# A change to a kernel

A Trainium2 kernel in raw Bass. Each change is traced through the code before it is run; then its result is given, and at the end why.

## The inputs

From the reference program:

~~~python
kernel_name = 'mk_decoder_postln_d2_seqx_r4_151b4e'
~~~

The reference program's inputs, by name, type and shape:

~~~text
x: float32 [16, 128, 512]
ctx_2048: float32 [16, 128, 512]
L0_attn_wq_down: float32 [512, 192]
L0_attn_q_norm_w: float32 [192]
L0_attn_wq_up: float32 [192, 2048]
L0_attn_wq_rope: float32 [192, 1024]
L0_attn_wkv_down: float32 [512, 128]
L0_attn_kv_norm_w: float32 [128]
L0_attn_wkv_up: float32 [128, 4096]
L0_attn_wk_rope: float32 [512, 64]
L0_attn_wo: float32 [2048, 512]
L0_xattn_W_q: float32 [128, 512]
L0_xattn_W_kv: float32 [128, 1024]
L0_xattn_W_out: float32 [512, 128]
L0_xattn_b_out: float32 [128]
L0_ffn_in_gamma: float32 [512]
L0_ffn_in_beta: float32 [512]
L0_ffn_agg_w: float32 [512, 512]
L0_ffn_agg_b: float32 [512]
L0_ffn_pn_gamma: float32 [512]
L0_ffn_pn_beta: float32 [512]
L0_ffn_d1_w: float32 [512, 2048]
L0_ffn_d1_b: float32 [2048]
L0_ffn_d2_w: float32 [2048, 512]
L0_ffn_d2_b: float32 [512]
L0_ffn_bc_w: float32 [512, 512]
L0_ffn_bc_b: float32 [512]
L0_ffn_gate_w: float32 [512, 512]
L0_ffn_gate_b: float32 [512]
L0_ffn_out_gamma: float32 [512]
L0_ffn_out_beta: float32 [512]
L1_attn_Wq: float32 [512, 512]
L1_attn_bq: float32 [512]
L1_attn_Wk: float32 [512, 512]
L1_attn_bk: float32 [512]
L1_attn_Wv: float32 [512, 512]
L1_attn_bv: float32 [512]
L1_attn_Wo: float32 [512, 512]
L1_attn_bo: float32 [512]
L1_xattn_w: float32 [512]
L1_xattn_u: float32 [512]
L1_ffn_w1: float32 [2048, 512]
L1_ffn_w2: float32 [512, 2048]
~~~

## The kernel

This version passes the check below. Parts that the changes do not touch are left out, as marked.

~~~python
from contextlib import ExitStack
import concourse.bass as bass
from concourse import mybir
F32 = mybir.dt.float32
F32R = mybir.dt.float32r
BF16 = mybir.dt.bfloat16
ACT = mybir.ActivationFunctionType
ALU = mybir.AluOpType
X = mybir.AxisListType.X
B, T, D = 16, 128, 512
NC = D // 128
H0, QR, KVR, DN, DR = 16, 192, 128, 128, 64
# ... lines 13 to 16 left out
class Bank:
    def __init__(self, ctx, nc, name, uses, shared=None):
        self.t = shared.t if shared else ctx.enter_context(nc.psum_tensor(name, [128, 512], F32))
        self.filled = ctx.enter_context(nc.semaphore(name + "_filled"))
        self.drained = ctx.enter_context(nc.semaphore(name + "_drained"))
        self.order = {u: n for n, (u, _) in enumerate(uses)}
        self.before = {}
# ... lines 24 to 27 left out
        self.after = {u: self.before[u] + parts for u, parts in uses}
# ... lines 29 to 35 left out
class Steps:
    def __init__(self, ctx, nc, name, steps):
        self.sem = ctx.enter_context(nc.semaphore(name))
# ... lines 39 to 50 left out
def wait_apart(eng, sem, value, tick):
    eng.wait_ge(sem, value)
    eng.sem_inc(tick, 1)
def reciprocal_deviation(pool, moments, at, steps, b, var, rstd, power, eps, tick, one="eps", two="rstd"):
    wait_apart(pool, moments, at, tick)
# ... lines 56 to 58 left out
def layer0_attention(nc, dram):
    with ExitStack() as ctx:
        def sb(name, shape, dt=F32):
            return ctx.enter_context(nc.sbuf_tensor(name, shape, dt))
        def sem(name):
            return ctx.enter_context(nc.semaphore(name))
        ident = sb("ident", [128, 128])
# ... lines 66 to 84 left out
        with ExitStack() as prep:
# ... lines 86 to 88 left out
            wo = prep.enter_context(nc.sbuf_tensor("wo", [128, H0, D], F32))
            fold = [prep.enter_context(nc.psum_tensor(f"fold{i}", [128, 512], F32)) for i in range(8)]
            a_in = prep.enter_context(nc.semaphore("absorb_inputs_loaded"))
            vo_in = prep.enter_context(nc.semaphore("output_inputs_loaded"))
            folded = prep.enter_context(nc.semaphore("fold_filled"))
            kept = prep.enter_context(nc.semaphore("fold_drained"))
# ... lines 95 to 97 left out
            def _(sp):
# ... lines 99 to 102 left out
                sp.dma_start(wo[:], dram["wo0"]).then_inc(vo_in, 16)
# ... lines 104 to 110 left out
            def _(pool):
                pool.memset(ident[:], 0.0).then_inc(made, 1)
# ... lines 113 to 115 left out
                pool.affine_select(out=ident[:], in_=ident[:], compare_op=ALU.not_equal, fill=1.0, base=0,
# ... lines 117 to 120 left out
            def _(pe):
# ... lines 122 to 129 left out
                for h in range(H0):
                    pe.wait_ge(kept, h + 1)
                    pe.matmul(fold[h % 8][:], wvT[:, h, :], wo[:, h, :], start=True, stop=True).then_inc(folded, 1)
# ... lines 133 to 261 left out
        def _(pe):
            def first(b):
                return isinstance(b, int) and b == 0
            def attn(b, s, ended):
                if s == XT:
                    pe.wait_ge(x_in, b * 16 + 16)
                    pe.wait_ge(at.drained, at.empty(b, "x"))
                    for c in range(NC):
                        mm = pe.transpose(at.t[:, c * 128:(c + 1) * 128], xin[:, c * 128:(c + 1) * 128], ident[:])
# ... lines 271 to 278 left out
                if s == CT:
# ... lines 280 to 282 left out
                    for c in range(2):
                        pe.transpose(at.t[0:QC, c * 128:(c + 1) * 128], lat[:, c * QC:(c + 1) * QC], ident[:])
                    pe.transpose(at.t[:, 256:384], kvc[:], ident[:])
                    pe.transpose(at.t[:, 384:512], kr[:], ident[:]).then_inc(at.filled, 1)
# ... lines 287 to 320 left out
                if s in PT:
# ... lines 322 to 326 left out
                    for j in range(4):
                        mm = pe.transpose(at.t[:, j * 128:(j + 1) * 128], pa[:, g % 2, j * 128:(j + 1) * 128], ident[:])
# ... lines 329 to 371 left out
            def turn(b, t):
# ... lines 373 to 375 left out
                for m in range(4):
                    mm = pe.transpose(bank.t[:, m * 128:(m + 1) * 128], px[:, t % 4, m * 128:(m + 1) * 128], ident[:])
# ... lines 378 to 732 left out
            def slots(before, b, ahead):
                for t in range(TX):
                    if t + 1 < TX and b is not None:
                        norm(b, t + 1)
                    if t + 1 == TX and ahead is not None:
                        norm(ahead, 0)
                    if t == YB_SUM and before is not None:
                        finish(before)
                    if ahead is not None:
                        attn(ahead, t)
            slots(None, None, 0)
            slots(None, 0, 1)
            with pool.Fori(1, B - 1) as b:
                slots(b - 1, b, b + 1)
            slots(B - 2, B - 1, None)
            finish(B - 1)
MAGIC = 12582912.0
HID = 2048
# ... lines 751 to 757 stand in the diff
        d1 = sb("d1", [128, NC, HID])
        d2 = sb("d2", [128, NH, D])
        sq_w = sb("square_weight", [128, NC, D])
        small = {n: sb(n, [B, D]) for n in ("ing", "inb", "aggb", "png", "pnb", "d2b", "bcb")}
        d1b = sb("d1b", [B, HID])
        th = sb("th", [B, D])
        tb = sb("tb", [B, D])
        t = sb("t", [B, D])
        tT = sb("tT", [128, NC, B])
        h = sb("h", [B, HID])
        hT = sb("hT", [128, NH, B])
        st = sb("st", [B, 8])
        rs = sb("rs", [B, 1])
        power = sb("powerb", [B, 1])
        ones = sb("ones", [128, 128])
        ws = sb("ws", [128, HID])
        ws2 = sb("ws2", [128, HID])
        dg2 = sb("dg2", [128, 128])
        wb = sb("wb", [128, HID], BF16)
        dg = sb("dg", [128, D])
        wsum = sb("wsum", [128, 4])
# ... lines 779 to 785 stand in the diff
            pool_s = Steps(c, nc, "first_gpsimd", "power ones eps rstd")
            pe_s = Steps(c, nc, "first_tensor", "t agg")
            tp = c.enter_context(nc.psum_tensor("tp", [128, 512], F32))
            ps = c.enter_context(nc.psum_tensor("ps", [128, 512], F32))
            block = c.enter_context(nc.Block())
            @block.sync
            def _(sp):
# ... lines 793 to 804 stand in the diff
                pool.memset(ones[:], 1.0).then_inc(*pool_s.did("ones"))
                pool.wait_ge(dve_s.sem, dve_s.at(0, "moments"))
                pool.tensor_scalar(rs[:], st[:, 7:8], 1e-6, 1.0, ALU.add, ALU.mult).then_inc(*pool_s.did("eps"))
                pool.wait_ge(pool_s.sem, pool_s.at(0, "eps"))
# ... lines 809 to 815 stand in the diff
                dve.wait_ge(pool_s.sem, pool_s.at(0, "rstd"))
                dve.tensor_scalar(t[:], th[:], st[:, 6:7], rs[:, 0:1], ALU.subtract, ALU.mult)\
                    .then_inc(*dve_s.did("normed"))
                dve.wait_ge(dve_s.sem, dve_s.at(0, "normed"))
                dve.tensor_tensor(t[:], t[:], small["ing"][:], ALU.mult).then_inc(*dve_s.did("scaled"))
                dve.wait_ge(dve_s.sem, dve_s.at(0, "scaled"))
                dve.tensor_tensor(t[:], t[:], small["inb"][:], ALU.add).then_inc(*dve_s.did("t"))
                dve.wait_ge(pe_s.sem, pe_s.at(0, "agg"))
                dve.tensor_tensor(th[:], ps[0:B, :], small["aggb"][:], ALU.add).then_inc(*dve_s.did("th"))
            @block.scalar
            def _(act):
                act.wait_ge(pe_s.sem, pe_s.at(0, "t"))
                act.activation(tT[:].rearrange("p c m -> p (c m)"), tp[:, 0:NC * B], ACT.Copy)\
                    .then_inc(*act_s.did("tT"))
            @block.tensor
            def _(pe):
                pe.wait_ge(dve_s.sem, dve_s.at(0, "t"))
                for n in range(NC):
# ... lines 834 to 839 stand in the diff
        with ExitStack() as c:
            act_s = Steps(c, nc, "steps_scalar", "g0 g1 w1b g2 w2b g3")
            dve_s = Steps(c, nc, "steps_vector", "stats moments normed scaled t biased "
                          "sum1 mean1 inv1 a10 a11 a12 a13 shift1 diag1 sum2 mean2 inv2 a2 shift2 diag2")
            pool_s = Steps(c, nc, "steps_gpsimd", "eps rstd")
            pe_tick = c.enter_context(nc.semaphore("tensor_waits"))
            w1_in = c.enter_context(nc.semaphore("w1_rows_loaded"))
            w2_in = c.enter_context(nc.semaphore("w2_rows_loaded"))
            start = c.enter_context(nc.semaphore("staging_free"))
            tt = Bank(c, nc, "tt", [("t", 1)])
            ht = Bank(c, nc, "ht", [(f"h{n}", 1) for n in range(4)])
            hb = [Bank(c, nc, "ha", [("h0", 1), ("h2", 1)]), Bank(c, nc, "hb", [("h1", 1), ("h3", 1)])]
            dy = Bank(c, nc, "dy", [("y", 1)])
            tw = Bank(c, nc, "tw", [(f"a{n}", 1) for n in range(4)] + [(f"b{n}", 1) for n in range(4)])
            ts = Bank(c, nc, "ts", [("a", 1), ("b", 1)])
            banks = [tt, ht, *hb, dy, tw, ts]
            twb = tw.t[:].bitcast(BF16)[:, 0:512]
# ... lines 857 to 862 stand in the diff
                                 dram["w1"][bass.ds(k, 1)].rearrange("o p j n -> (o p) j n")).then_inc(w1_in, 16)
                    sp.dma_start(ws2[:], dram["w2"][bass.ds(k, 1)].rearrange("o p n -> (o p) n")).then_inc(w2_in, 16)
            @block.gpsimd
            def _(pool):
                with pool.Fori(0, K_STEPS) as k:
                    reciprocal_deviation(pool, dve_s.sem, dve_s.at(k, "moments"), pool_s, k, st[:, 7:8], rs[:],
                                         power[:], 1e-6, tick)
            @block.vector
            def _(dve):
# ... lines 872 to 878 stand in the diff
                    cols = slice(n * D, (n + 1) * D)
                    dve.wait_ge(dve_s.sem, dve_s.at(k, "biased"))
                    dve.tensor_tensor(h[:, cols], bank.t[0:B, :], d1b[:, cols], ALU.add).then_inc(bank.drained, 1)
                with dve.Fori(0, K_STEPS) as k:
                    dve.wait_ge(dy.drained, k * 1 + START)
                    dve.bn_stats(st[:, 0:6], th[:]).then_inc(*dve_s.did("stats"))
                    wait_apart(dve, dve_s.sem, dve_s.at(k, "stats"), tick2)
                    dve.bn_aggr(st[:, 6:8], st[:, 0:6]).then_inc(*dve_s.did("moments"))
                    dve.wait_ge(pool_s.sem, pool_s.at(k, "rstd"))
                    dve.tensor_scalar(t[:], th[:], st[:, 6:7], rs[:, 0:1], ALU.subtract, ALU.mult)\
                        .then_inc(*dve_s.did("normed"))
                    dve.wait_ge(dve_s.sem, dve_s.at(k, "normed"))
                    dve.tensor_tensor(t[:], t[:], small["png"][:], ALU.mult).then_inc(*dve_s.did("scaled"))
                    dve.wait_ge(dve_s.sem, dve_s.at(k, "scaled"))
                    dve.tensor_tensor(t[:], t[:], small["pnb"][:], ALU.add).then_inc(*dve_s.did("t"))
                    dve.tensor_tensor(tb[:], th[:], small["d2b"][:], ALU.add).then_inc(*dve_s.did("biased"))
                    dve.wait_ge(w1_in, k * 16 + 16)
                    rows = ws[:].rearrange("p (j n) -> p j n", j=4)
# ... lines 897 to 907 left out
                    dve.tensor_tensor(dg[:].rearrange("p (j n) -> p j n", j=4), spread(ident[:], 4),
# ... lines 909 to 924 left out
                    dve.tensor_scalar(dg2[:], ident[:], wscale[:, 0:1], None, ALU.mult).then_inc(*dve_s.did("diag2"))
                    hidden(k, 2)
                    for j in range(4):
                        dve.wait_ge(tw.filled, tw.full(k, f"a{j}"))
                        dve.tensor_copy(W["w1q"][:, :, bass.ds(k * 512 + j * 128, 128)],
# ... lines 930 to 934 left out
            def _(act):
# ... lines 936 to 943 left out
                with act.Fori(0, K_STEPS) as k:
# ... lines 945 to 955 left out
                    act.activation(W["s1"][:, bass.ds(k * 512, 512)], ts.t[:], ACT.Copy).then_inc(ts.drained, 1)
# ... lines 957 to 960 left out
                    for n in range(4):
                        act.wait_ge(tw.filled, tw.full(k, f"b{n}"))
                        act.activation(W["w2q"][:, 4 * n:4 * n + 4, bass.ds(k * 128, 128)],
                                       twb.rearrange("p (c n) -> p c n", c=4), ACT.Copy).then_inc(tw.drained, 1)
                    act.wait_ge(ts.filled, ts.full(k, "b"))
                    act.activation(W["s2"][:, bass.ds(k * 128, 128)], ts.t[:, 0:128], ACT.Copy).then_inc(ts.drained, 1)
                    turned(k, 3)
                    act.wait_ge(ts.drained, ts.read(k, "b"))
                    act.sem_inc(start, 1)
            @block.tensor
            def _(pe):
                def up(k, n):
                    bank = hb[n % 2]
                    pe.wait_ge(bank.drained, bank.empty(k, f"h{n}"))
                    for c_ in range(NC):
                        mm = pe.matmul(bank.t[0:B, :], tT[:, c_, :], d1[:, c_, n * D:(n + 1) * D],
                                       start=(c_ == 0), stop=(c_ == NC - 1))
                    mm.then_inc(bank.filled, 1)
                def down(k, n):
                    pe.wait_ge(act_s.sem, act_s.at(k, f"g{n}"))
                    wait_apart(pe, ht.drained, ht.empty(k, f"h{n}"), pe_tick)
                    for j in range(4):
                        mm = pe.transpose(ht.t[:, j * B:(j + 1) * B], h[:, (4 * n + j) * 128:(4 * n + j + 1) * 128],
                                          ident[0:B, 0:B])
                    mm.then_inc(ht.filled, 1)
                    pe.wait_ge(ht.drained, ht.read(k, f"h{n}"))
# ... lines 987 to 992 stand in the diff
                        mm.then_inc(dy.filled, 1)
                def ternary(k, which, view):
                    for n in range(4):
                        pe.wait_ge(tw.drained, tw.empty(k, f"{which}{n}"))
# ... lines 997 to 1003 stand in the diff
                    for n in range(NC):
                        mm = pe.transpose(tt.t[:, n * B:(n + 1) * B], t[:, n * 128:(n + 1) * 128], ident[0:B, 0:B])
                    mm.then_inc(tt.filled, 1)
                    pe.wait_ge(tt.drained, tt.read(k, "t"))
                    up(k, 0)
                    up(k, 1)
                    down(k, 0)
                    up(k, 2)
                    down(k, 1)
                    pe.wait_ge(act_s.sem, act_s.at(k, "w1b"))
                    ternary(k, "a", lambda n, j: wb[:, n * D + j * 128:n * D + (j + 1) * 128])
                    pe.wait_ge(dve_s.sem, dve_s.at(k, "diag1"))
                    pe.wait_ge(ts.drained, ts.empty(k, "a"))
                    pe.matmul(ts.t[:], ones[:], dg[:], start=True, stop=True).then_inc(ts.filled, 1)
                    up(k, 3)
                    down(k, 2)
                    pe.wait_ge(act_s.sem, act_s.at(k, "w2b"))
                    ternary(k, "b", lambda n, j: wb[:, (4 * n + j) * 128:(4 * n + j + 1) * 128])
# ... lines 1022 to 1025 left out
        with ExitStack() as c:
            steps = Steps(c, nc, "last_steps", "turned tT bc summed halved")
            bc_in = c.enter_context(nc.semaphore("bc_loaded"))
            out = c.enter_context(nc.semaphore("half_broadcast_stored"))
# ... lines 1030 to 1034 left out
            def _(sp):
                sp.dma_start(sq_w[:], dram["bc"]).then_inc(bc_in, 16)
                sp.wait_ge(steps.sem, steps.at(0, "halved"))
                sp.dma_start(dram["hb"], t[:]).then_inc(out, 16)
                sp.wait_ge(out, 16)
            @block.tensor
            def _(pe):
                for n in range(NC):
                    mm = pe.transpose(tp[:, n * B:(n + 1) * B], th[:, n * 128:(n + 1) * 128], ident[0:B, 0:B])
                mm.then_inc(*order["turned"])
                pe.wait_ge(bc_in, 16)
                pe.wait_ge(steps.sem, steps.at(0, "tT"))
                for n in range(NC):
                    mm = pe.matmul(ps[0:B, :], tT[:, n, :], sq_w[:, n, :], start=(n == 0), stop=(n == NC - 1))
                mm.then_inc(*order["bc"])
            @block.vector
            def _(dve):
                dve.wait_ge(steps.sem, steps.at(0, "turned"))
                dve.tensor_copy(tT[:].rearrange("p c m -> p (c m)"), tp[:, 0:NC * B]).then_inc(*order["tT"])
                dve.wait_ge(steps.sem, steps.at(0, "bc"))
                dve.tensor_tensor(t[:], ps[0:B, :], small["bcb"][:], ALU.add).then_inc(*order["summed"])
# ... lines 1056 to 1069 stand in the diff
        power = sb("power2", [128, 1])
        wreset = sb("wreset", [128, NC, T])
        reset = sb("reset", [128, NC, T])
        x2 = sb("x2t", [128, D])
        hb = sb("hbt", [128, D])
        xT = sb("xTt", [128, NC, 128])
        tg = sb("tg", [128, D])
        r3 = sb("r3", [128, D])
        st = sb("st3", [128, 8])
        rs = sb("rs3", [128, 1])
        st4 = sb("st4", [128, 8])
        rs4 = sb("rs4", [128, 1])
        x3b = sb("x3b", [128, D])
        r4 = sb("r4", [128, D])
        x3T = sb("x3Tt", [128, NC, 128])
        qT = sb("qT1", [128, 4, 128])
        kT = sb("kT1", [128, 4, 128])
        v = sb("v1", [128, D])
# ... lines 1088 to 1106 left out
        r5 = sb("r5", [128, D])
        x5 = sb("x5", [128, D])
        st5 = sb("st5", [128, 8])
        rs5 = sb("rs5", [128, 1])
        sc = sb("sc", [128, 8])
        tq = sb("tq", [128, D])
        hmax = sb("hmax", [128, 4])
        xq = sb("xq", [128, D], BF16)
        xqT = sb("xqT", [128, NC, 128], BF16)
        h = sb("h1", [128, HID])
        hq = sb("hq", [128, HID], BF16)
        hqT = sb("hqT", [128, NH, 128], BF16)
        e = Bank(ctx, nc, "e", [("x2T", 1), ("gate", 1)])
        f = [Bank(ctx, nc, "f0", [("x3T", 1), ("s0", 1), ("p0", 1), ("o", 1), ("y", 1)]),
             Bank(ctx, nc, "f1", [("q", 1), ("s1", 1), ("p1", 1)]),
             Bank(ctx, nc, "f2", [("k", 1), ("s2", 1), ("p2", 1)]),
             Bank(ctx, nc, "f3", [("v", 1), ("s3", 1), ("p3", 1)])]
        kv = Bank(ctx, nc, "kv", [("kT", 1), ("vT", 1)])
        g = [Bank(ctx, nc, "g0", [("wkv", 1), ("h0", 1), ("h2", 1), ("t0", 1), ("t2", 1), ("y", 1)]),
             Bank(ctx, nc, "g1", [("xq", 1), ("h1", 1), ("h3", 1), ("t1", 1), ("t3", 1)])]
        weights_in = sem("second_weights_loaded")
        set_up = sem("recurrence_tables_made")
        x2_in, hb_in, cx_in, stored = sem("x2_loaded"), sem("half_broadcast_loaded"), sem("ctx2_loaded"), sem("out_stored")
        D1_ = Steps(ctx, nc, "stage1_vector", "gsum mixed stats moments normed x2sum stats3 moments3 x3")
        A1 = Steps(ctx, nc, "stage1_scalar", "tanh")
        P1 = Steps(ctx, nc, "stage1_gpsimd", "epsf rstdf og ob eps3 rstd3")
        D2 = Steps(ctx, nc, "stage2_vector", "max0 max1 max2 max3 inv0 inv1 inv2 inv3 stats moments x4")
        A2 = Steps(ctx, nc, "stage2_scalar", "exp0 exp1 exp2 exp3")
        P2 = Steps(ctx, nc, "stage2_gpsimd", "x3b norm0 norm1 norm2 norm3 eps rstd")
        D3 = Steps(ctx, nc, "stage3_vector", "on no a e a2 e2 e2v p q ap num aq den inv y")
        A3 = Steps(ctx, nc, "stage3_scalar", "x4r expo expn")
        P3 = Steps(ctx, nc, "stage3_gpsimd", "uk before wo ev")
        D4 = Steps(ctx, nc, "stage4_vector", "stats moments x5 amax clip inv127 s127 m127 round bound "
                   "hm0 hm1 hm2 hm3 hmax hclip hinv hs127 hm127 hround0 hbound0 hround1 hbound1 scaled stats6 moments6 out")
        A4 = Steps(ctx, nc, "stage4_scalar", "xq g0 g1 g2 g3 hq0 hq1")
        P4 = Steps(ctx, nc, "stage4_gpsimd", "eps rstd eps6 rstd6")
        SLOTS = 9
        def pipeline(eng, stages):
            def iteration(i):
                for s in range(SLOTS):
                    for lead, stage in stages:
                        if not isinstance(i, int) or 0 <= i + lead < B:
                            stage(i + lead, s)
            for i in range(-4, 0):
                iteration(i)
            with eng.Fori(0, B - 4) as i:
                iteration(i)
            for i in range(B - 4, B):
                iteration(i)
        def first(b):
            return isinstance(b, int) and b == 0
        block = ctx.enter_context(nc.Block())
        def row(name, b):
# ... lines 1160 to 1171 stand in the diff
                sp.dma_start(tile[:], dram[n]).then_inc(weights_in, 16)
            def next_x2(b, s):
                if s == 1 and not (isinstance(b, int) and b == B - 1):
                    sp.wait_ge(D1_.sem, D1_.at(b, "x2sum"))
                    sp.wait_ge(x2_in, b * 16 + 16)
                    sp.dma_start(x2[:], row("x2", b + 1)).then_inc(x2_in, 16)
                    sp.wait_ge(hb_in, b * 16 + 16)
                    sp.dma_start(hb[:], dram["hb"][bass.ds(b + 1, 1), :].to_broadcast([128, D])).then_inc(hb_in, 16)
            def next_ctx(b, s):
                if s == 1 and not (isinstance(b, int) and b == B - 1):
                    sp.wait_ge(kv.filled, kv.full(b, "vT"))
                    sp.wait_ge(cx_in, b * 16 + 16)
                    sp.dma_start(cx[:], row("ctx", b + 1)).then_inc(cx_in, 16)
            def store(b, s):
                if s == 8:
                    sp.wait_ge(D4.sem, D4.at(b, "out"))
                    sp.dma_start(row("out", b), r5[:]).then_inc(stored, 16)
            pipeline(sp, ((0, store), (1, next_ctx), (3, next_x2)))
            sp.wait_ge(stored, B * 16 + START)
        @block.tensor
        def _(pe):
            def turn(bank, use, b, src, to=None):
# ... lines 1194 to 1196 left out
                for c in range(4):
                    mm = pe.transpose(dst[:, c * 128:(c + 1) * 128], src[:, c * 128:(c + 1) * 128],
                                      identb[:] if half else ident[:])
                mm.then_inc(bank.filled, 1)
            def stage1(b, s):
# ... lines 1202 to 1204 left out
                if s == 6:
                    pe.wait_ge(e.drained, e.read(b, "x2T"))
                    for c in range(NC):
                        mm = pe.matmul(e.t[:], xT[:, c, :], gate[:, c, :], start=(c == 0), stop=(c == NC - 1))
                    mm.then_inc(e.filled, 1)
            def stage2a(b, s):
# ... lines 1211 to 1213 left out
                if s == 5:
                    pe.wait_ge(f[0].drained, f[0].read(b, "x3T"))
                    for bank, use, w in ((f[1], "q", wq), (f[2], "k", wk)):
# ... lines 1217 to 1223 left out
                    for c in range(NC):
                        mm = pe.matmul(f[3].t[:], x3T[:, c, :], wv[:, c, :], start=(c == 0), stop=(c == NC - 1))
# ... lines 1226 to 1230 left out
                        pe.wait_ge(f[j].drained, f[j].empty(b, f"s{j}"))
                        r = slice(j * D1, (j + 1) * D1)
                        for m in range(4):
                            mm = pe.matmul(f[j].t[:, m * 128:(m + 1) * 128], qT[r, m, :], kT[r, m, :], start=True, stop=True)
                        mm.then_inc(f[j].filled, 1)
            def stage2b(b, s):
                if s in (0, 1):
                    for j in (2 * s, 2 * s + 1):
                        pe.wait_ge(P2.sem, P2.at(b, f"norm{j}"))
                        turn(f[j], f"p{j}", b, p[:, j, :])
                if s == 1:
                    pe.wait_ge(f[0].drained, f[0].empty(b, "o"))
                    for j in range(4):
                        pe.wait_ge(f[j].drained, f[j].read(b, f"p{j}"))
                        for m in range(4):
                            n = (4 * m + j) * D1
                            mm = pe.matmul(f[0].t[j * D1:(j + 1) * D1, m * 128:(m + 1) * 128], v[:, n:n + D1],
                                           pT[:, j, m * 128:(m + 1) * 128], start=True, stop=True)
                    mm.then_inc(f[0].filled, 1)
                if s == 2:
                    pe.wait_ge(f[0].drained, f[0].read(b, "o"))
                    for c in range(NC):
                        mm = pe.matmul(f[0].t[:], oT[:, c, :], wo[:, c, :], start=(c == 0), stop=(c == NC - 1))
                    mm.then_inc(f[0].filled, 1)
            def stage3(b, s):
                if s == 0:
                    pe.wait_ge(D2.sem, D2.at(b, "x4"))
                    turn(kv, "kT", b, x4[:])
                if s == 1:
                    pe.wait_ge(cx_in, b * 16 + 16)
                    turn(kv, "vT", b, cx[:])
            def stage4(b, s):
                if s == 0:
                    pe.wait_ge(D3.sem, D3.at(b, "y"))
                    turn(g[0], "wkv", b, no[:])
                if s == 2:
                    pe.wait_ge(A4.sem, A4.at(b, "xq"))
                    turn(g[1], "xq", b, xq[:])
                if s in (3, 4):
                    if s == 3:
                        pe.wait_ge(g[1].drained, g[1].read(b, "xq"))
                    for n in (2 * s - 6, 2 * s - 5):
                        bank = g[n % 2]
                        pe.wait_ge(bank.drained, bank.empty(b, f"h{n}"))
                        for c in range(NC):
                            mm = pe.matmul(bank.t[:], xqT[:, c, :], W["w1q"][:, c, n * D:(n + 1) * D],
                                           start=(c == 0), stop=(c == NC - 1))
                        mm.then_inc(bank.filled, 1)
                if s == 6:
                    for n in range(4):
                        pe.wait_ge(A4.sem, A4.at(b, f"hq{n // 2}"))
                        turn(g[n % 2], f"t{n}", b, hq[:, n * D:(n + 1) * D])
                if s == 7:
                    pe.wait_ge(g[1].drained, g[1].read(b, "t3"))
                    pe.wait_ge(g[0].drained, g[0].empty(b, "y"))
# ... lines 1286 to 1292 stand in the diff
            def drain(bank, use, b, out, **kw):
                act.wait_ge(bank.filled, bank.full(b, use))
                src = bank.t[:].bitcast(BF16)[:, 0:D] if out.dtype == BF16 else bank.t[:]
                act.activation(out, src, ACT.Copy, **kw).then_inc(bank.drained, 1)
            def flat(t):
                return t.rearrange("p c m -> p (c m)")
            def stage1(b, s):
                if s == 5:
                    drain(e, "x2T", b, flat(xT[:]))
                if s == 6:
                    act.wait_ge(e.drained, e.read(b, "gate"))
                    act.activation(tg[:], tg[:], ACT.Tanh, scale=0.5).then_inc(*A1.did("tanh"))
            def stage2a(b, s):
                if s == 4:
                    drain(f[0], "x3T", b, flat(x3T[:]))
                if s == 5:
                    drain(f[3], "v", b, v[:])
                if s == 7:
                    for j in range(4):
# ... lines 1312 to 1342 left out
                if s == 6:
                    for n in range(2):
                        act.wait_ge(D4.sem, D4.at(b, f"hbound{n}"))
                        act.activation(hq[:, n * HID // 2:(n + 1) * HID // 2], h[:, n * HID // 2:(n + 1) * HID // 2], ACT.Copy,
                                       bias=-MAGIC).then_inc(*A4.did(f"hq{n}"))
                    for n in (0, 2):
                        drain(g[0], f"t{n}", b, flat(hqT[:, 4 * n:4 * n + 4, :]))
            pipeline(act, ((0, stage4), (1, stage3), (2, stage2b), (3, stage2a), (4, stage1)))
        @block.gpsimd
        def _(pool):
            cst = Steps(ctx, nc, "constants_gpsimd", "power causal reset w z mask r resets")
            pool.memset(power[:], -0.5).then_inc(*cst.did("power"))
            pool.memset(causal[:], 0.0).then_inc(*cst.did("causal"))
            pool.memset(reset[:], 0.0).then_inc(*cst.did("reset"))
            pool.memset(on[:, 0:1], 0.0).then_inc(*cst.did("w"))
            pool.memset(pn[:, 0:1], 0.0)
            pool.memset(qn[:, 0:1], 0.0).then_inc(*cst.did("z"))
            pool.wait_ge(cst.sem, cst.at(0, "z"))
# ... lines 1361 to 1367 stand in the diff
            pool.wait_ge(cst.sem, cst.at(0, "resets"))
            pool.sem_inc(set_up, 1)
            def stage1(b, s):
                if s == 7:
                    reciprocal_deviation(pool, D1_.sem, D1_.at(b, "moments"), P1, b, st[:, 7:8], rs[:], power[:], 1e-6,
                                         tick, "epsf", "rstdf")
                if s == 8:
                    pool.wait_ge(D1_.sem, D1_.at(b, "normed"))
                    pool.tensor_tensor(r3[:], r3[:], rows["og"][:], ALU.mult).then_inc(*P1.did("og"))
                    pool.wait_ge(P1.sem, P1.at(b, "og"))
                    pool.tensor_tensor(r3[:], r3[:], rows["ob"][:], ALU.add).then_inc(*P1.did("ob"))
            def stage1b(b, s):
                if s == 1:
                    reciprocal_deviation(pool, D1_.sem, D1_.at(b, "moments3"), P1, b, st[:, 7:8], rs[:], power[:], 1e-5,
                                         tick, "eps3", "rstd3")
            def stage2a(b, s):
                if s == 4:
                    pool.wait_ge(D1_.sem, D1_.at(b, "x3"))
# ... lines 1386 to 1388 left out
                if s == 7:
                    for j in range(4):
                        wait_apart(pool, D2.sem, D2.at(b, f"inv{j}"), tick)
# ... lines 1392 to 1395 left out
            def stage2b(b, s):
                if s == 2:
                    reciprocal_deviation(pool, D2.sem, D2.at(b, "moments"), P2, b, st4[:, 7:8], rs4[:], power[:], 1e-5,
                                         tick)
            def stage3(b, s):
# ... lines 1401 to 1405 left out
                if s == 1:
# ... lines 1407 to 1409 left out
                    pool.wait_ge(P3.sem, P3.at(b, "before"))
                    pool.tensor_tensor(a2[:, 0, :].rearrange("p (c t) -> p c t", c=NC),
                                       ob_[:].rearrange("p (c t) -> p c t", c=NC),
                                       cols["ww"][:].rearrange("p (c o) -> p c o", o=1).to_broadcast([128, NC, T]),
                                       ALU.add).then_inc(*P3.did("wo"))
                if s == 3:
                    pool.wait_ge(A3.sem, A3.at(b, "expo"))
                    pool.tensor_tensor(uk[:], ae[:, 1, :], vv[:], ALU.mult).then_inc(*P3.did("ev"))
            def stage4(b, s):
                if s == 0:
                    reciprocal_deviation(pool, D4.sem, D4.at(b, "moments"), P4, b, st5[:, 7:8], rs5[:], power[:], 1e-5,
                                         tick, "eps", "rstd")
                if s == 7:
                    reciprocal_deviation(pool, D4.sem, D4.at(b, "moments6"), P4, b, st5[:, 7:8], rs5[:], power[:], 1e-5,
                                         tick, "eps6", "rstd6")
            pipeline(pool, ((0, stage4), (1, stage3), (2, stage2b), (3, stage1b), (3, stage2a), (4, stage1)))
        @block.vector
        def _(dve):
# ... lines 1428 to 1434 stand in the diff
            def each(ap):
                return ap.rearrange("p (c o) -> p c o", o=1).to_broadcast([128, 4, 128])
            def moments(steps, b, tile, stats, one, two):
                dve.bn_stats(stats[:, 0:6], tile).then_inc(*steps.did(one))
                wait_apart(dve, steps.sem, steps.at(b, one), tick2)
                dve.bn_aggr(stats[:, 6:8], stats[:, 0:6]).then_inc(*steps.did(two))
            def after(steps, b, step):
                dve.wait_ge(steps.sem, steps.at(b, step))
            def stage1(b, s):
                if s == 6:
                    dve.wait_ge(e.filled, e.full(b, "gate"))
                    dve.tensor_tensor(tg[:], e.t[:], rows["gb"][:], ALU.add).then_inc(e.drained, 1)
                if s == 7:
                    dve.wait_ge(A1.sem, A1.at(b, "tanh"))
                    dve.wait_ge(hb_in, b * 16 + 16)
                    if not first(b):
                        dve.wait_ge(f[0].filled, f[0].full(b - 1, "x3T"))
                        dve.wait_ge(P2.sem, P2.at(b - 1, "x3b"))
# ... lines 1453 to 1503 left out
            def stage3(b, s):
# ... lines 1505 to 1511 left out
                if s == 2:
                    dve.wait_ge(P3.sem, P3.at(b, "before"))
# ... lines 1514 to 1519 left out
                    dve.wait_ge(P3.sem, P3.at(b, "wo"))
# ... lines 1521 to 1544 left out
            def stage4(b, s):
# ... lines 1546 to 1578 left out
                if s in (3, 4):
                    for n in (2 * s - 6, 2 * s - 5):
                        bank = g[n % 2]
                        dve.wait_ge(bank.filled, bank.full(b, f"h{n}"))
                        dve.scalar_tensor_tensor(h[:, n * D:(n + 1) * D], bank.t[:], sc[:, 3:4],
                                                 W["s1"][:, n * D:(n + 1) * D], ALU.mult, ALU.mult).then_inc(bank.drained, 1)
# ... lines 1585 to 1597 left out
                                        g[1].t[:].bitcast(BF16)[:, 0:D]).then_inc(g[1].drained, 1)
                if s == 7:
                    dve.wait_ge(g[0].filled, g[0].full(b, "y"))
                    dve.wait_ge(stored, b * 16 + START)
                    dve.scalar_tensor_tensor(r5[:], g[0].t[:], sc[:, 7:8], W["s2"][:], ALU.mult, ALU.mult)\
                        .then_inc(g[0].drained, 1)
                    dve.wait_ge(g[0].drained, g[0].read(b, "y"))
                    dve.tensor_tensor(r5[:], r5[:], x5[:], ALU.add).then_inc(*D4.did("scaled"))
                    after(D4, b, "scaled")
                    moments(D4, b, r5[:], st5, "stats6", "moments6")
                if s == 8:
                    dve.wait_ge(P4.sem, P4.at(b, "rstd6"))
                    dve.tensor_scalar(r5[:], r5[:], st5[:, 6:7], rs5[:, 0:1], ALU.subtract, ALU.mult).then_inc(*D4.did("out"))
            pipeline(dve, ((0, stage4), (1, stage3), (2, stage2b), (3, stage1b), (3, stage2a), (4, stage1)))
def build(nc, dram):
    layer0_attention(nc, dram)
    with ExitStack() as ctx:
        def sb(name, shape, dt=F32):
# ... lines 1616 to 1621 stand in the diff
        tick2 = ctx.enter_context(nc.semaphore("vector_waits2"))
        with ExitStack() as c:
            made = c.enter_context(nc.semaphore("identities_made"))
            block = c.enter_context(nc.Block())
            @block.gpsimd
            def _(pool):
                pool.memset(ident[:], 0.0).then_inc(made, 1)
                pool.memset(identb[:], 0.0).then_inc(made, 1)
                pool.wait_ge(made, 2)
# ... lines 1631 to 1638 stand in the diff
    rows = lambda w: np.ascontiguousarray(w.reshape(-1, 128, w.shape[1]).transpose(1, 0, 2))
    up = a["L0_attn_wkv_up"].reshape(KVR, H0, DN + 128)
    freq = np.float32(1.0) / np.float32(10000.0) ** (np.arange(0, DR, 2, dtype=np.float32) / np.float32(DR))
    angle = np.outer(np.arange(T, dtype=np.float32), freq)
    scale = np.float32(1.0) / np.sqrt(np.float32(DN + DR))
    cos, sin = np.cos(angle), np.sin(angle)
    out = {
        "x": a["x"], "ctx": a["ctx_2048"],
        "wd": rows(np.concatenate([a["L0_attn_wq_down"], a["L0_attn_wkv_down"], a["L0_attn_wk_rope"]], axis=1)),
        "wqT": a["L0_attn_wq_up"].reshape(QR, H0, DN).transpose(2, 1, 0),
        "wkT": up[:, :, :DN].transpose(2, 1, 0),
        "wvT": up[:, :, DN:].transpose(2, 1, 0),
        "wo0": a["L0_attn_wo"].reshape(H0, 128, D).transpose(1, 0, 2),
        "wqr": a["L0_attn_wq_rope"].reshape(2, QC, H0 * DR).transpose(1, 0, 2),
        "qnw": a["L0_attn_q_norm_w"].reshape(2, QC).T,
        "kvnw": a["L0_attn_kv_norm_w"].reshape(KVR, 1),
        "cosk": cos, "sink": sin,
        "cosq": np.tile(np.repeat((cos * scale).T, 2, axis=0), (2, 1)),
# ... lines 1657 to 1663 left out
    out.update({
# ... lines 1665 to 1668 left out
        "agg": rows(a["L0_ffn_agg_w"]), "bc": rows(a["L0_ffn_bc_w"]), "gate": rows(a["L0_ffn_gate_w"]),
        "d1": rows(a["L0_ffn_d1_w"]), "d2": rows(a["L0_ffn_d2_w"]),
        "w1": a["L1_ffn_w1"].reshape(K_STEPS, 4, 128, D).transpose(0, 2, 1, 3),
        "w2": a["L1_ffn_w2"].reshape(K_STEPS, 128, HID),
        "wq1": rows(a["L1_attn_Wq"].T), "wk1": rows(a["L1_attn_Wk"].T), "wv1": rows(a["L1_attn_Wv"].T),
        "wo1": rows(a["L1_attn_Wo"].T),
# ... lines 1675 to 1683 left out
    dram = {k: nc.dram_tensor(f"dram_{k}_in", v.shape, mybir.dt.from_np(v.dtype), kind="ExternalInput").ap()
            for k, v in arrays.items()}
# ... lines 1686 to 1691 left out
~~~

## The check

Each version is built for the chip and then run in the instruction-level simulator with its race detector on. The run must end, and the outputs must be finite and agree with the reference within bounds. A version can fail by a data race, a semaphore race, a deadlock, NaN or inf, wrong values, a read of memory that it has not written, or a refusal by the build. The simulator fills memory that was never written with NaN and refuses most reads of bytes that still belong to an earlier tile.

## Change 1, to the kernel above

~~~diff
--- before.py
+++ after.py
@@ -751,7 +751,7 @@
 NH = HID // 128
 K_STEPS = 4
 NEVER = -1.0e38
-def thought(nc, dram, W, ident, identb, tick, tick2):
+def thought(nc, dram, W, ident, identb, tick, tick2, second_in):
     with ExitStack() as ctx:
         def sb(name, shape, dt=F32):
             return ctx.enter_context(nc.sbuf_tensor(name, shape, dt))
@@ -779,7 +779,10 @@
         wscale = sb("wscale", [128, 4])
         winv = sb("winv", [128, 4])
         weights_in = ctx.enter_context(nc.semaphore("thought_weights_loaded"))
-        d_in = ctx.enter_context(nc.semaphore("step_weights_loaded"))
+        d_in = ctx.enter_context(nc.semaphore("step_vectors_loaded"))
+        agg_in = ctx.enter_context(nc.semaphore("agg_loaded"))
+        d1_in = ctx.enter_context(nc.semaphore("d1_loaded"))
+        d2_in = ctx.enter_context(nc.semaphore("d2_loaded"))
         with ExitStack() as c:
             act_s = Steps(c, nc, "first_scalar", "tT")
             dve_s = Steps(c, nc, "first_vector", "stats moments normed scaled t th")
@@ -793,12 +796,12 @@
                 sp.dma_start(th[:], dram["x2"][:, T - 1, :]).then_inc(weights_in, 16)
                 for n in ("ing", "inb", "aggb"):
                     sp.dma_start(small[n][:], dram[n].to_broadcast([B, D])).then_inc(weights_in, 16)
-                sp.dma_start(sq_w[:], dram["agg"]).then_inc(weights_in, 16)
-                sp.dma_start(d1[:], dram["d1"]).then_inc(d_in, 16)
-                sp.dma_start(d2[:], dram["d2"]).then_inc(d_in, 16)
+                sp.dma_start(sq_w[:], dram["agg"]).then_inc(agg_in, 16)
                 for n in ("png", "pnb", "d2b", "bcb"):
                     sp.dma_start(small[n][:], dram[n].to_broadcast([B, D])).then_inc(d_in, 16)
                 sp.dma_start(d1b[:], dram["d1b"].to_broadcast([B, HID])).then_inc(d_in, 16)
+                sp.dma_start(d1[:], dram["d1"]).then_inc(d1_in, 16)
+                sp.dma_start(d2[:], dram["d2"]).then_inc(d2_in, 16)
             @block.gpsimd
             def _(pool):
                 pool.memset(power[:], -0.5).then_inc(*pool_s.did("power"))
@@ -809,7 +812,7 @@
                 pool.tensor_tensor(rs[:], rs[:], power[:], ALU.pow).then_inc(*pool_s.did("rstd"))
             @block.vector
             def _(dve):
-                dve.wait_ge(weights_in, 80)
+                dve.wait_ge(weights_in, 64)
                 dve.bn_stats(st[:, 0:6], th[:]).then_inc(*dve_s.did("stats"))
                 dve.wait_ge(dve_s.sem, dve_s.at(0, "stats"))
                 dve.bn_aggr(st[:, 6:8], st[:, 0:6]).then_inc(*dve_s.did("moments"))
@@ -834,6 +837,7 @@
                     mm = pe.transpose(tp[:, n * B:(n + 1) * B], t[:, n * 128:(n + 1) * 128], ident[0:B, 0:B])
                 mm.then_inc(*pe_s.did("t"))
                 pe.wait_ge(act_s.sem, act_s.at(0, "tT"))
+                pe.wait_ge(agg_in, 16)
                 for n in range(NC):
                     mm = pe.matmul(ps[0:B, :], tT[:, n, :], sq_w[:, n, :], start=(n == 0), stop=(n == NC - 1))
                 mm.then_inc(*pe_s.did("agg"))
@@ -857,6 +861,8 @@
             block = c.enter_context(nc.Block())
             @block.sync
             def _(sp):
+                for n in ("gate", "wq1", "wk1", "wv1"):
+                    sp.dma_start(W[n][:], dram[n]).then_inc(second_in, 16)
                 with sp.Fori(0, K_STEPS) as k:
                     sp.wait_ge(start, k + 1)
                     sp.dma_start(ws[:].rearrange("p (j n) -> p j n", j=4),
@@ -872,7 +878,7 @@
                 for bank in banks:
                     dve.engine_nop().then_inc(bank.drained, START)
                 dve.engine_nop().then_inc(start, 1)
-                dve.wait_ge(d_in, 112)
+                dve.wait_ge(d_in, 80)
                 def hidden(k, n):
                     bank = hb[n % 2]
                     dve.wait_ge(bank.filled, bank.full(k, f"h{n}"))
@@ -987,6 +993,8 @@
                     if n == 0:
                         pe.wait_ge(dy.drained, dy.empty(k, "y"))
                     for j in range(4):
+                        if n == 0 and j == 0:
+                            pe.wait_ge(d2_in, 16)
                         mm = pe.matmul(dy.t[0:B, :], hT[:, 4 * n + j, :], d2[:, 4 * n + j, :],
                                        start=(n == 0 and j == 0), stop=(n == 3 and j == 3), skip_group_check=True)
                     if n == 3:
@@ -997,7 +1005,7 @@
                         for j in range(4):
                             mm = pe.transpose(twb[:, j * 128:(j + 1) * 128], view(n, j), identb[:])
                         mm.then_inc(tw.filled, 1)
-                pe.wait_ge(d_in, 112)
+                pe.wait_ge(d1_in, 16)
                 with pe.Fori(0, K_STEPS) as k:
                     pe.wait_ge(dve_s.sem, dve_s.at(k, "t"))
                     wait_apart(pe, tt.drained, tt.empty(k, "t"), pe_tick)
@@ -1056,14 +1064,14 @@
                 dve.wait_ge(steps.sem, steps.at(0, "summed"))
                 dve.tensor_scalar(t[:], t[:], 0.5, None, ALU.mult).then_inc(*order["halved"])
 H1, D1 = 16, 32
-def second_layer(nc, dram, W, ident, identb, tick, tick2):
+def second_layer(nc, dram, W, ident, identb, tick, tick2, second_in):
     with ExitStack() as ctx:
         def sb(name, shape, dt=F32):
             return ctx.enter_context(nc.sbuf_tensor(name, shape, dt))
         def sem(name):
             return ctx.enter_context(nc.semaphore(name))
-        gate = sb("gate", [128, NC, D])
-        wq, wk, wv, wo = (sb(n, [128, NC, D]) for n in ("wq1", "wk1", "wv1", "wo1"))
+        gate, wq, wk, wv = (W[n] for n in ("gate", "wq1", "wk1", "wv1"))
+        wo = sb("wo1", [128, NC, D])
         rows = {n: sb(n, [128, D]) for n in ("gb", "og", "ob", "bo")}
         cols = {n: sb(n, [128, 4]) for n in ("bq", "bk", "bv", "wu", "ww")}
         causal = sb("causal2", [128, 128])
@@ -1160,12 +1168,9 @@
             return dram[name][bass.ds(b, 1)].rearrange("o p n -> (o p) n") if not isinstance(b, int) else dram[name][b]
         @block.sync
         def _(sp):
-            names = [(gate, "gate"), (wq, "wq1"), (wk, "wk1"), (wv, "wv1"), (wo, "wo1")]
             sp.dma_start(x2[:], dram["x2"][0]).then_inc(x2_in, 16)
             sp.dma_start(hb[:], dram["hb"][0:1, :].to_broadcast([128, D])).then_inc(hb_in, 16)
             sp.dma_start(cx[:], dram["ctx"][0]).then_inc(cx_in, 16)
-            for tile, name in names:
-                sp.dma_start(tile[:], dram[name]).then_inc(weights_in, 16)
             for n, tile in rows.items():
                 sp.dma_start(tile[:], dram[n].to_broadcast([128, D])).then_inc(weights_in, 16)
             for n, tile in cols.items():
@@ -1286,7 +1291,7 @@
                     for c in range(NH):
                         mm = pe.matmul(g[0].t[:], hqT[:, c, :], W["w2q"][:, c, :], start=(c == 0), stop=(c == NH - 1))
                     mm.then_inc(g[0].filled, 1)
-            pe.wait_ge(weights_in, 14 * 16)
+            pe.wait_ge(second_in, 4 * 16)
             pipeline(pe, ((1, stage3), (2, stage2b), (3, stage2a), (4, stage1), (0, stage4)))
         @block.scalar
         def _(act):
@@ -1361,7 +1366,7 @@
             pool.affine_select(out=causal[:], in_=causal[:], compare_op=ALU.is_ge, fill=MASKED, base=0,
                                pattern=[[-1, 128]], channel_multiplier=1).then_inc(*cst.did("mask"))
             pool.memset(reset[:, :, 0:1], NEVER).then_inc(*cst.did("r"))
-            pool.wait_ge(weights_in, 14 * 16)
+            pool.wait_ge(weights_in, 9 * 16)
             pool.wait_ge(cst.sem, cst.at(0, "r"))
             pool.tensor_tensor(wreset[:], reset[:], cols["ww"][:].rearrange("p (c o) -> p c o", o=1)
                                .to_broadcast([128, NC, T]), ALU.add).then_inc(*cst.did("resets"))
@@ -1428,7 +1433,7 @@
             for bank in [e, *f, kv, *g]:
                 dve.engine_nop().then_inc(bank.drained, START)
             dve.engine_nop().then_inc(stored, START)
-            dve.wait_ge(weights_in, 14 * 16)
+            dve.wait_ge(weights_in, 9 * 16)
             dve.wait_ge(set_up, 1)
             def wide(ap):
                 return ap.rearrange("p (c t) -> p c t", c=4)
@@ -1616,6 +1621,8 @@
             return ctx.enter_context(nc.sbuf_tensor(name, shape, dt))
         W = {"w1q": sb("w1q", [128, NC, HID], BF16), "w2q": sb("w2q", [128, NH, D], BF16),
              "s1": sb("s1", [128, HID]), "s2": sb("s2", [128, D])}
+        W.update({n: sb(n, [128, NC, D]) for n in ("gate", "wq1", "wk1", "wv1")})
+        second_in = ctx.enter_context(nc.semaphore("second_matrices_loaded"))
         ident = sb("identf", [128, 128])
         identb = sb("identb", [128, 128], BF16)
         tick = ctx.enter_context(nc.semaphore("gpsimd_waits2"))
@@ -1631,8 +1638,8 @@
                 for m in (ident, identb):
                     pool.affine_select(out=m[:], in_=m[:], compare_op=ALU.not_equal, fill=1.0, base=0,
                                        pattern=[[-1, 128]], channel_multiplier=1).then_inc(made, 1)
-        thought(nc, dram, W, ident, identb, tick, tick2)
-        second_layer(nc, dram, W, ident, identb, tick, tick2)
+        thought(nc, dram, W, ident, identb, tick, tick2, second_in)
+        second_layer(nc, dram, W, ident, identb, tick, tick2, second_in)
 def layouts(i):
     import numpy as np
     a = {k: np.asarray(v) for k, v in i.items()}
~~~

### Trace

1. The hunks in order.
   - `thought` gains the parameter `second_in`.
   - `d_in` is renamed, and `agg_in`, `d1_in` and `d2_in` are new.
   - In the first sync block, `agg` now signals `agg_in`. `d1` and `d2` move after the vectors and signal their own semaphores.
   - The vector wait on `weights_in` goes from 80 to 64.
   - The tensor queue gains `wait_ge(agg_in, 16)`.
   - The loop block's sync queue loads `gate, wq1, wk1, wv1` into `W` on `second_in`.
   - The vector wait on `d_in` goes from 112 to 80.
   - `down` gains a wait on `d2_in`, and the tensor wait on `d_in` becomes `d1_in`.
   - `second_layer` takes four matrices from `W` and keeps `wo = sb("wo1", ...)`. The `names` list and its DMA loop go.
   - The tensor wait becomes `second_in` at 64. The gpsimd and vector waits on `weights_in` go from 224 to 144.
   - `build` allocates the four tiles and `second_in`, and passes them on.

2. First block of `thought`, counts. `weights_in` now gets `th` plus `ing, inb, aggb`: 4 × 16 = 64, which equals the vector wait. `sq_w` is read only by `pe.matmul(ps[0:B, :], tT[:, n, :], sq_w[:, n, :])`. The line `pe.wait_ge(agg_in, 16)` stands just before that loop, so the full increment of that single DMA is required.

3. `d_in` counts. Four vectors (`png, pnb, d2b, bcb`) and `d1b` make 5 × 16 = 80, the value that vector waits for. Their printed readers, `small["png"]`, `small["pnb"]`, `small["d2b"]` and `d1b[:, cols]`, are all on vector after that wait. `bcb` is read on vector in a later block. The full sum of 80 requires all five DMAs to complete, so their mutual order does not matter.

4. `d1` and `d2`. The tensor queue runs `pe.wait_ge(d1_in, 16)` before its Fori, so `up(k, 0)` at k = 0 reads a loaded `d1`. Is `d2` read anywhere before its wait? The first `down` call is `down(k, 0)`. With n = 0 and j = 0 it waits `d2_in >= 16` before the first matmul into `dy`. Calls with n = 1, 2, 3 follow on the same queue. At k = 1 and k = 3 the semaphore still stands at 16, so the wait passes. The increment comes from a DMA in an earlier block, and nothing in this loop must run to produce it, so no cycle arises.

5. Early loads of the four matrices. `sp.dma_start(W[n][:], dram[n]).then_inc(second_in, 16)` runs for four names before the Fori. `ws` and `ws2` loads follow on sync with their own semaphores. Destinations are [128, 4, 512] F32, the shape that the removed lines used. Nothing in `thought` reads these tiles. They are allocated in `build`, outside its ExitStack, so they stay alive through `second_layer`. Tensor there waits 4 × 16 = 64, matching four DMAs of 16. The readers `gate[:, c, :]` and `wv[:, c, :]` are tensor matmuls after the wait.

6. Space during `thought`, in bytes per partition. `W` old: 16384 + 16384 + 8192 + 2048 = 43008. The four new tiles are 32768, giving 75776. The identities are 512 + 256, giving 76544. In `thought`:
   - `d1`, `d2`, `sq_w`: 73728
   - `small`: 14336
   - `d1b`: 8192
   - `th`, `tb`, `t`: 6144
   - `tT`: 256
   - `h`: 8192
   - `hT`: 1024
   - `st`, `rs`, `power`: 40
   - `ones`: 512
   - `ws`, `ws2`: 16384
   - `dg2`: 512
   - `wb`: 4096
   - `dg`: 2048
   - `wsum`, `wscale`, `winv`: 48

   These sum to 135512, and the total is 212056. The Trainium skill's SBUF page gives 224 KiB active less 16 KiB scratch, about 208 KiB. That leaves about 800 bytes, and rounding the five smallest tiles up to 32 bytes adds only 104. It fits narrowly on these figures. In `second_layer` the same four tiles only change owner, so its total stays the same.

7. The removed DMA loop in `second_layer`. It had five entries: `gate, wq1, wk1, wv1, wo1`. Four are now loaded in `thought`. Who loads the fifth? `W.update({n: ... for n in ("gate", "wq1", "wk1", "wv1")})` leaves `wo1` out, and so does the sync loop on `second_in`. The remaining sync lines load `x2`, `hb`, `cx`, then `rows` (`gb, og, ob, bo`) and `cols` (`bq, bk, bv, wu, ww`). After them come only `next_x2`, `next_ctx` and `store`. The new constant agrees: 4 + 5 = 9 DMAs, `9 * 16` = 144, with no slot for `wo`. Left-out lines are unchanged from code whose load of `wo1` stood in the removed list. The `wo` and `dram["wo0"]` of `layer0_attention` are another tile in a closed stack.

8. Is `wo` read? The tile is allocated by `wo = sb("wo1", [128, NC, D])`. In `stage2b` at s = 2, tensor issues `pe.matmul(f[0].t[:], oT[:, c, :], wo[:, c, :], start=(c == 0), stop=(c == NC - 1))` for c = 0..3. The pipeline gives `stage2b` lead 2, so its first trip with b = 0 comes at i = -2, and it recurs for all 16 rows. Before it stands only `pe.wait_ge(f[0].drained, f[0].read(b, "o"))`, which brings no data into `wo`. The bytes hold either nothing or what a released tile of `thought` or layer 0 left. Both are forbidden reads under the check, and this one happens on every schedule.

9. Remaining places: waits that went away. Tensor no longer waits for `rows` and `cols`. `rows["gb"]` is read on vector after `weights_in >= 144`; gpsimd reads `rows["og"]` and `cols["ww"]` after its own wait. Could scalar read a bias early through the weaker tensor gate? The printed scalar work that precedes any vector result is the `x2T` drain, with no such operand. The `tanh` step reads vector's `tg`, made after vector's wait. Other scalar lines are left out.

10. Weighing. Counts, shapes, names and space close for all but one buffer. `wo` in `second_layer` has lost its only writer and is still read by the output projection of the first batch row. The steps before it that read `x3T` and make q, k and v use loaded matrices, so this is the first fault met. NaN in the output would be a consequence of the same read. The forecast is a refusal at, or report of, a read of memory never written or left by an earlier tile.

Verdict before the run: it reads memory that it has not written, or goes out of bounds (chance of passing: 3 in 100).

### Result

The version read memory that it had not written, or went out of bounds.

~~~text
RuntimeError: Attempt to read data for sbuf tensor wo1 (id: 103) accessed memory that's potentially conflicting with
  - d1 (line 757, 
~~~

## Trying a fix

Steps 7 and 8 found this: `wo1`, id 103, has no writer. Line 757 is the `return` inside the `sb` of `thought`, which made `d1`, whose freed bytes `wo1` overlaps; the message is cut there. The repair must load `wo` and make tensor wait for it.

~~~diff
--- before.py
+++ after.py
@@ -1172,4 +1172,5 @@
             sp.dma_start(hb[:], dram["hb"][0:1, :].to_broadcast([128, D])).then_inc(hb_in, 16)
             sp.dma_start(cx[:], dram["ctx"][0]).then_inc(cx_in, 16)
+            sp.dma_start(wo[:], dram["wo1"]).then_inc(second_in, 16)
             for n, tile in rows.items():
                 sp.dma_start(tile[:], dram[n].to_broadcast([128, D])).then_inc(weights_in, 16)
@@ -1292,5 +1293,5 @@
                         mm = pe.matmul(g[0].t[:], hqT[:, c, :], W["w2q"][:, c, :], start=(c == 0), stop=(c == NH - 1))
                     mm.then_inc(g[0].filled, 1)
-            pe.wait_ge(second_in, 4 * 16)
+            pe.wait_ge(second_in, 5 * 16)
             pipeline(pe, ((1, stage3), (2, stage2b), (3, stage2a), (4, stage1), (0, stage4)))
         @block.scalar
~~~

Four loads in `thought` and one in `second_layer` give 5 × 16 = 80, so the tensor wait passes only when all five have landed, before any read of `wo`. No tile is added, and the 144 on `weights_in` is unchanged. The remaining risk is a left-out scalar read of `rows` or `cols` that relied on the old tensor wait; the printed order puts vector's wait before such work, so a pass is likely. Chance of passing: 90 in 100.

The patched version passed the check.

The run confirms that loading `wo1` and counting it on tensor cures the fault; the patched version was not run on a chip. The sum of 80 holds the whole tensor pipeline for a matrix first read in `stage2b` at `s == 2`, as the old tensor wait of `14 * 16` did. The early loads of the other four matrices stay. The forecast's risk about scalar rested on left-out lines, and no race was reported there.

## Why change 1 failed

The rule that decides is the stated check, which refuses most reads of bytes that still belong to an earlier tile, this matmul's read of `wo` among them. Before the change, the entry `(wo, "wo1")` in `names` and the tensor wait `14 * 16` protected the read.

A chip would meet the fault too: by the code, nothing loads the output matrix, so the projection would multiply by leftovers such as `d1` data (not run).

The trace in hindsight. The forecast before the run of the change was right. Step 7 decided it by asking who loads the fifth matrix, and step 8 followed the tile to its first reader at b = 0, i = -2. The result settles step 8's open alternative for the bytes reported: a released tile, not untouched memory. It also shows that the build accepted the space, of which step 6 left about 800 bytes. Step 7 used the removed list to argue that no left-out line loads `wo1`; the patched version, which adds that load, fits this. Step 9 left scalar's unprinted operands open; the patched version adds no wait on scalar and passed.

To carry over. When a change moves some entries of a load list to an earlier phase and deletes the list, match every old entry to a new writer and a wait before its first reader. A wait constant that matches the remaining DMAs does not show that each tile still has a load.
